# A change to a kernel

A Trainium2 kernel in raw Bass. Each change is traced through the code before it is run; then its result is given, and at the end why.

## The inputs

From the reference program:

~~~python
kernel_name = 'mk_gnn_resnorm_d1_gnn_r64_184bc8'
_drawn_inputs = setup_inputs
def setup_inputs(seed: int=0):
    np.random.seed(seed)
    _w = jnp.asarray
    def _rec_inputs():
        import jax
        import jax.numpy as jnp
        _gk = jax.random.key(seed)
        x = -0.0003713 + 1 * jax.random.normal(jax.random.fold_in(_gk, 1), (50000, 256), jnp.float32)
        src = jax.random.randint(jax.random.fold_in(_gk, 2), (25000,), 0, 50000, jnp.int32)
        dst = jnp.minimum((50000 * jax.random.uniform(jax.random.fold_in(_gk, 3), (25000,)) ** 2.0).astype(jnp.int32), 49999)
        _o = jnp.argsort(dst, stable=True)
        src = src[_o]
        dst = dst[_o]
        return (x, src, dst)
    x, src, dst = _rec_inputs()
    def _L0_gnn_setup():
        import jax, jax.numpy as jnp
        import numpy as np
        N = 50000
        E = 500000
        D = 256
        key = jax.random.key(seed)
        ks = jax.random.split(key, 12)
        s = 0.02
        x = jax.random.normal(ks[0], (N, D), dtype=jnp.float32)
        edge_index = jax.random.randint(ks[1], (2, E), 0, N, dtype=jnp.int64)
        W1 = jax.random.normal(ks[2], (D, 2 * D), dtype=jnp.float32) * s
        b1 = jax.random.normal(ks[3], (D,), dtype=jnp.float32) * s
        W2 = jax.random.normal(ks[4], (D, D), dtype=jnp.float32) * s
        b2 = jax.random.normal(ks[5], (D,), dtype=jnp.float32) * s
        w_ih = jax.random.normal(ks[6], (3 * D, D), dtype=jnp.float32) * s
        w_hh = jax.random.normal(ks[7], (3 * D, D), dtype=jnp.float32) * s
        b_ih = jax.random.normal(ks[8], (3 * D,), dtype=jnp.float32) * s
        b_hh = jax.random.normal(ks[9], (3 * D,), dtype=jnp.float32) * s
        gamma = jnp.ones((D,), dtype=jnp.float32)
        beta = jnp.zeros((D,), dtype=jnp.float32)
        return {'x': x, 'edge_index': edge_index, 'W1': W1, 'b1': b1, 'W2': W2, 'b2': b2, 'w_ih': w_ih, 'w_hh': w_hh, 'b_ih': b_ih, 'b_hh': b_hh, 'gamma': gamma, 'beta': beta}
    _L0_gnn_all = _L0_gnn_setup()
    _L0_gnn_in = {k: v for k, v in _L0_gnn_all.items() if k in ('W1', 'b1', 'W2', 'b2', 'w_ih', 'w_hh', 'b_ih', 'b_hh', 'gamma', 'beta')}
    del _L0_gnn_all
    return {'x': x, 'src': src, 'dst': dst, 'L0_gnn_W1': _L0_gnn_in['W1'], 'L0_gnn_b1': _L0_gnn_in['b1'], 'L0_gnn_W2': _L0_gnn_in['W2'], 'L0_gnn_b2': _L0_gnn_in['b2'], 'L0_gnn_w_ih': _L0_gnn_in['w_ih'], 'L0_gnn_w_hh': _L0_gnn_in['w_hh'], 'L0_gnn_b_ih': _L0_gnn_in['b_ih'], 'L0_gnn_b_hh': _L0_gnn_in['b_hh'], 'L0_gnn_gamma': _L0_gnn_in['gamma'], 'L0_gnn_beta': _L0_gnn_in['beta']}
def setup_inputs(seed=0):
    import zlib
    import numpy as np
    out = dict(_drawn_inputs(seed))
    spreads = {'L0_gnn_gamma': (1.0, 0.2), 'L0_gnn_beta': (0.0, 0.1)}
    factors = {'L0_gnn_W1': 7.12,
     'L0_gnn_b1': 8.0,
     'L0_gnn_W2': 6.92,
     'L0_gnn_b2': 8.0,
     'L0_gnn_w_ih': 6.696,
     'L0_gnn_b_ih': 5.35,
     'L0_gnn_b_hh': 8.0}
    for name, (base, spread) in spreads.items():
        noise = np.random.default_rng([zlib.crc32(name.encode()), seed]).standard_normal(out[name].shape)
        drawn = base * np.exp(spread * noise) if base else spread * noise
        out[name] = jnp.asarray(drawn.astype(out[name].dtype))
    for name, factor in factors.items():
        out[name] = (out[name] * factor).astype(out[name].dtype)
    return out
~~~

## The kernel

This version passes the check below. Parts that the changes do not touch are left out, as marked.

~~~python
from contextlib import ExitStack
import numpy as np
import concourse.bass as bass
from concourse import mybir
P = 128
D = 256
KC = D // P
G3 = 3 * D
NODES = 50000
EDGES = 25000
BLOCKS = 392
PAIRS = BLOCKS // 2
NODES_PAD = BLOCKS * P
TILES = 196
EDGES_PAD = TILES * P
QUAD = 4
SPAN = QUAD * P
LAG = 2 * QUAD
QU = 4
# ... lines 20 to 28 stand in the diff
EMPTY = float(1 << 20)
T_LOW = 8
CODE_EXP = 127 + 10 - 24
EPS_LN = 1e-5
EPS_CNT = 1e-8
C_IDENT, C_FROM, C_IOTA = 0, P, 2 * P
C_BLOCK = 3 * P
C_CODE = C_BLOCK + BLOCKS
C_PART = C_CODE + TILES
C_SLOT = C_PART + 1
C_ALL = C_SLOT + P
def constants():
    c = np.zeros((P, C_ALL), np.float32)
# ... lines 42 to 51 left out
def gnn_layer(nc, x, xt, src, dst, w1t, b1, w2, b2, wiht, whht, bih, bhh, gamma, beta, consts, out):
    f32, f32r, i32 = mybir.dt.float32, mybir.dt.float32r, mybir.dt.int32
    fp16 = mybir.dt.float16
    ACT, ALU = mybir.ActivationFunctionType, mybir.AluOpType
    ctx = ExitStack()
    with ctx:
        def sb(name, shape, dt=f32, until=ctx):
            return until.enter_context(nc.sbuf_tensor(name, shape, dt))
        def sem(name):
            return ctx.enter_context(nc.semaphore(name))
        def sems(name, n):
            return [sem(f"{name}{i}") for i in range(n)]
        messages = nc.dram_tensor("messages", [EDGES_PAD, ROW], f32, kind="Internal").ap()
        sums = [nc.dram_tensor(f"sums{h}", [PAIRS * P, ROW], f32, kind="Internal").ap() for h in range(2)]
        tile_blocks = nc.dram_tensor("tile_blocks", [TILES, P], fp16, kind="Internal").ap()
        counts = nc.dram_tensor("counts", [2, BLOCKS * P], f32, kind="Internal").ap()
        cst = sb("cst", [P, C_ALL])
        ident = cst[:, C_IDENT:C_IDENT + P]
        from_here, every, iota = (sb(n, [P, P], fp16) for n in ("from_here", "every", "iota"))
        slots = sb("slots", [P, P], fp16)
        blocks = sb("blocks", [P, BLOCKS], fp16)
        iota1 = sb("iota1", [P, P])
        srci, dsti = sb("srci", [P, TILES], i32), sb("dsti", [P, TILES], i32)
        blkf, locf, ranks = (sb(n, [P, TILES]) for n in ("blkf", "locf", "ranks"))
        slot_row = sb("slot_row", [P, BLOCKS], i32)
        slot_used = sb("slot_used", [P, BLOCKS])
        rcount = sb("rcount", [P, BLOCKS])
        whh = sb("whh", [P, KC, G3])
        wxh, wxl = sb("wxh", [P, KC, G3], f32r), sb("wxl", [P, KC, G3], f32r)
        bias_hn = sb("bias_hn", [P, D], f32r)
        bias_rows = sb("bias_rows", [P, ROW], f32r)
        ones = sb("ones", [P, P], f32r)
        gammab, betab = sb("gammab", [P, D]), sb("betab", [P, 2 * D])
# ... lines 85 to 90 stand in the diff
        before, put = sb("before", [P, ROW], f32r, until=early), sb("put", [P, ROW], f32r, until=early)
        total = sb("total", [P, 2, G3], until=early)
        bias_c, bias_gate = sb("bias_c", [P, G3], until=early), sb("bias_gate", [P, G3], until=early)
# ... lines 94 to 103 stand in the diff
        src_now, dst_now = sb("src_now", [P, 2, XE], i32, until=early), sb("dst_now", [P, 2, XE], i32, until=early)
# ... lines 105 to 112 stand in the diff
        w2s, b2s = sb("w2s", [P, KC, D], until=setup), sb("b2s", [P, KC], until=setup)
        b2b = sb("b2b", [P, KC, P], until=setup)
        wih = sb("wih", [P, KC, G3], until=setup)
        parity, place, pairi, loci = (sb(n, [P, TILES], i32, until=setup) for n in ("parity", "place", "pairi", "loci"))
        blkt = sb("blkt", [P, 2, P], fp16, until=setup)
        pairf, parityf = sb("pairf", [P, TILES], until=setup), sb("parityf", [P, TILES], until=setup)
        setup.close()
        msg = sb("msg", [P, EU, ROW], f32r, until=early)
        early.close()
        xs, xts = sb("xs", [P, QU, 2 * D]), sb("xts", [P, QU, 2 * D])
# ... lines 123 to 129 stand in the diff
        xh, xl = sb("xh", [P, QU, D], f32r), sb("xl", [P, QU, D], f32r)
        st1, ag1 = sb("st1", [P, QU, 2, 6]), sb("ag1", [P, QU, 2, 2])
        usum, nm2, sq2 = (sb(n, [P, QU, 2]) for n in ("usum", "nm2", "sq2"))
        ve1, ve2, rs1, rs2, nmr = (sb(n, [P, QU, 2]) for n in ("ve1", "ve2", "rs1", "rs2", "nmr"))
        uu, yy = sb("uu", [P, QU, 2 * D]), sb("yy", [P, QU, 2 * D])
        pn = [ctx.enter_context(nc.psum_tensor(f"banks{i}", [P, 2, 2, 512], f32)) for i in range(2)]
        pe_t, p_cum = pn[0][:, 0, 0, :], pn[0][:, 0, 1, :]
        p_tab, p_cnt = pn[0][:, 1, 0, :], pn[0][:, 1, 1, :]
        p_hid, p_g = pn[1][:, 0, :, :], pn[1][:, 1, :, :]
        ld_e, ld_c, ld_w1, ld_w = sem("ld_e"), sem("ld_c"), sem("ld_w1"), sem("ld_w")
        idx_ready, w1_hi, w1_ready = sem("idx_ready"), sem("w1_hi"), sem("w1_ready")
        wx_hi, wx_lo = sem("wx_hi"), sem("wx_lo")
        b2_ready, wc_mm, wc_hi, wc_lo = sem("b2_ready"), sem("wc_mm"), sem("wc_hi"), sem("wc_lo")
        rb_mm, rb_cp, rb_step, rb_ready = sem("rb_mm"), sem("rb_cp"), sem("rb_step"), sem("rb_ready")
        cn_ready, cn_mm, cn_cp, cn_put = sem("cn_ready"), sem("cn_mm"), sem("cn_cp"), sem("cn_put")
        idx_now = sem("idx_now")
        got_src, got_dst, e_stored = sems("got_src", XE), sems("got_dst", XE), sems("e_stored", EU)
        e_xt, e_hi, e_lo = sem("e_xt"), sem("e_hi"), sem("e_lo")
        e_hid, e_sil, e_sh, e_sl = sems("e_hid", KC), sems("e_sil", KC), sems("e_sh", KC), sems("e_sl", KC)
        e_g, e_gh, e_gl, e_loc = sems("e_g", 2), sems("e_gh", 2), sems("e_gl", 2), sem("e_loc")
        e_oh, e_cum, e_rank, e_one, e_tab = (sem(n) for n in ("e_oh", "e_cum", "e_rank", "e_one", "e_tab"))
        bt_mm, bt_cp, bt_put, e_later, e_slot = sem("bt_mm"), sem("bt_cp"), sem("bt_put"), sem("e_later"), sem("e_slot")
# ... lines 152 to 158 stand in the diff
        v_idx, v_got, v_one, v_sum, v_prev = (sem(n) for n in ("v_idx", "v_got", "v_one", "v_sum", "v_prev"))
# ... lines 160 to 166 stand in the diff
            if not isinstance(value, int) or value > 0:
                eng.wait_ge(s, value)
        def need_apart(eng, passed, s, value):
            need(eng, s, value)
            eng.sem_inc(passed)
        def slot(g, u):
            return g * 8 + u
# ... lines 174 to 177 left out
        def has_tile(g, u):
            return not isinstance(g, int) or 0 <= slot(g, u) < TILES
        def has_quad(g, u):
            return not isinstance(g, int) or 0 <= quad(g, u) < TILES // QUAD
        EDGE_SLOTS = TILES + LAG
        EDGE_HEAD = 12
        def edge_slots(eng, part, first=0, also=None):
            for n in range(first, EDGE_HEAD):
# ... lines 186 to 195 left out
        def nth(q, u):
            return (q if isinstance(q, int) else q - u) // QU + (0 if isinstance(q, int) else u // QU)
        def duo(q, u):
            return q // 2 + 1 if isinstance(q, int) else (q - u) // 2 + u // 2 + 1
        def node_turns(eng, parts, first, last):
            def step(q, u):
                for part, lag in parts:
                    if not isinstance(q, int) or 0 <= q + lag < PAIRS:
                        part(q + lag, (u + lag) % QU)
            head = QU * (-(min(lag for _, lag in parts) // QU) + 1)
            tail = PAIRS - QU * -(-max(lag for _, lag in parts) // QU)
            for q in range(first, head):
                step(q, q % QU)
            with eng.Fori(head // QU, tail // QU) as g:
                for u in range(QU):
                    step(g * QU + u, u)
            for q in range(tail, PAIRS + last):
                step(q, q % QU)
# ... lines 214 to 223 left out
        def _(sp):
            sp.dma_start(srci[:, :], src.rearrange("(p t) -> p t", p=P)).then_inc(ld_e, 16)
            sp.dma_start(dsti[:, :], dst.rearrange("(p t) -> p t", p=P)).then_inc(ld_e, 16)
            sp.dma_start(cst[:, :], consts).then_inc(ld_c, 16)
# ... lines 228 to 247 left out
            def load_near(g, u):
                if u % QUAD == 0 and has_quad(*ago(g, u, -QUAD)):
# ... lines 250 to 252 left out
                    sp.dma_start(near[:, side, :], rows.to_broadcast([P, SPAN])).then_inc(got_near[side], 16)
            def store_messages(g, u):
                g, u = ago(g, u, LAG)
                if has_tile(g, u):
# ... lines 257 to 259 left out
                    sp.wait_ge(e_loc, t + 1)
                    sp.dma_start(messages[bass.ds(t * P, P), :], msg[:, u % EU, :].bitcast(f32))\
                        .then_inc(e_stored[u % EU], 16)
# ... lines 263 to 270 left out
            with sp.If(n_levels > 1):
                sp.wait_ge(cn_put, 16 * len(CHUNKS))
                sp.sem_inc(v_cn)
                sp.wait_ge(v_zero, 4)
                for c in range(len(CHUNKS)):
                    store_counts(sp, c)
                with sp.Fori(0, PAIRS) as q:
                    for h in range(2):
                        sp.wait_ge(v_init, q * 2 + (h + 1))
                        sp.dma_start(sums[h][bass.ds(q * P, P), :], put[:, :].bitcast(f32)).then_inc(v_put, 16)
                        need_apart(sp, sp_passed, v_put, q * 32 + (16 * h + 16))
                sp.wait_ge(cn_put, 32 * len(CHUNKS))
                with sp.Fori(0, n_levels) as lv:
                    with sp.Fori(0, PAIRS) as q:
                        for h in range(2):
                            n = lv * BLOCKS + q * 2 + h
                            sp.dma_start(before[:, :].bitcast(f32), sums[h][bass.ds(q * P, P), :]).then_inc(v_prev, 16)
                            need_apart(sp, sp_passed, v_add, n + 1)
                            sp.dma_start(sums[h][bass.ds(q * P, P), :], put[:, :].bitcast(f32)).then_inc(v_put, 16)
                            need_apart(sp, sp_passed, v_put, n * 16 + 16 * (BLOCKS + 1))
# ... lines 291 to 299 stand in the diff
                need(sp, S["n_mm"], q - QU + 1)
                sp.dma_start(xts[:, u, :], xt[bass.ds(q * P, P), :]).then_inc(got_xt[u], 16)
            def load_rows(q, u):
                need(sp, S["n_diff"], q - QU + 1)
                need(sp, S["n_xb"], q - QU + 1)
                sp.dma_start(xs[:, u, :], x_pairs[bass.ds(q * P, P), :]).then_inc(got_x[u], 16)
            def store_y(q, u):
# ... lines 307 to 314 stand in the diff
            nc.gpsimd.indirect_dma_start(
                out=dst_tile, out_offset=None, in_=rows,
                in_offset=bass.IndirectOffsetOnAxis(ap=table, axis=0),
                bounds_check=bound, oob_is_err=False).then_inc(done, 16)
        @block.gpsimd
        def _(pool):
            last_row = pool.to_reg(EDGES_PAD - 1)
            pool.wait_ge(ld_e, 32)
            def gather_edges(t0, turn_no, side):
                if not isinstance(turn_no, int) or turn_no >= 2:
                    for u in range(XE):
                        pool.wait_ge(got_dst[u], 16 * (turn_no - 1))
                nc.gpsimd.tensor_copy(src_now[:, side, :], srci[:, bass.ds(t0, XE)]).then_inc(idx_now, 1)
                nc.gpsimd.tensor_copy(dst_now[:, side, :], dsti[:, bass.ds(t0, XE)]).then_inc(idx_now, 1)
                pool.wait_ge(idx_now, 2 * turn_no + 2)
                for u in range(XE):
                    need_apart(pool, pool_passed, e_xt, t0 + (u - XE + 1))
                    gather(xsrc[:, u, :], src_now[:, side, u:u + 1], x, got_src[u])
                    gather(xdst[:, u, :], dst_now[:, side, u:u + 1], x, got_dst[u])
# ... lines 334 to 339 stand in the diff
            pool.wait_ge(rb_ready, 2)
            for m in range(KC):
                pool.wait_ge(e_hid[m], TILES // QUAD)
                pool.wait_ge(e_sl[m], TILES // QUAD)
            for u in range(QU // 2, QU):
                for h in range(2):
                    nc.gpsimd.tensor_copy(mg[:, u, h, :], bias_rows[:, :].bitcast(f32)).then_inc(mg_zero, 1)
            pool.wait_ge(tab_ready, 1)
            pool.wait_ge(mg_zero, 2 * QU)
            for u in range(EU):
                pool.wait_ge(e_stored[u], 16 * (TILES // EU))
# ... lines 351 to 362 stand in the diff
                        if summed:
                            nc.gpsimd.dma_start(to, sums[h][bass.ds(q * P, P), :])\
                                .then_inc(got_m[2 * u + h], 16)
                        else:
                            gather(to, rows_now[:, 2 * u + h:2 * u + h + 1], messages, got_m[2 * u + h], last_row)
                def x_lo(q, u):
                    if not isinstance(q, int) or q >= 5:
                        pool.wait_ge(S["n_tg"], q - 3)
                    pool.wait_ge(S["n_xh"], q + 1)
                    need(pool, S["n_mm"], q - QU + 1)
                    nc.gpsimd.tensor_tensor(out=xl[:, u, :], in0=xts[:, u, D:2 * D], in1=xh[:, u, :].bitcast(f32),
                                            op=ALU.subtract).then_inc(S["n_xl"], 1)
                def add_beta(q, u):
                    need(pool, S["n_u"], q - QU + 1)
                    pool.wait_ge(got_x[u], 16 * (nth(q, u) + 1))
                    nc.gpsimd.tensor_tensor(out=xb[:, u, :], in0=xs[:, u, :], in1=betab[:, :], op=ALU.add)\
                        .then_inc(S["n_xb"], 1)
# ... lines 380 to 387 left out
                def inv_std2(q, u):
                    if u % 2 == 1:
                        pool.wait_ge(S["n_v2"], q + 1)
                        need(pool, S["n_y"], q - QU + 1)
# ... lines 392 to 395 left out
                node_turns(pool, ((inv_std1, -2), (inv_std2, -5), (x_lo, 1), (add_beta, -2), (gather_rows, 4), (copy_rows, 5)), first=-5, last=5)
# ... lines 397 to 399 left out
            with pool.If(n_levels > 1):
                with pool.Fori(0, n_levels) as lv:
                    with pool.Fori(0, BLOCKS) as b:
                        n = lv * BLOCKS + b
                        pool.wait_ge(v_rows, lv + 1)
                        pool.wait_ge(v_sum, n + 1)
                        nc.gpsimd.tensor_copy(rows_now[:, 0:1], slot_row[:, bass.ds(b, 1)]).then_inc(v_idx, 1)
# ... lines 407 to 413 stand in the diff
        @block.scalar
        def _(act):
            act.wait_ge(ld_w1, 16)
# ... lines 417 to 420 left out
            def edge_hi(g, u):
                t, k = slot(g, u), quad(g, u)
                act.wait_ge(e_xt, t + 1)
                need(act, e_hid[1], k - 1)
                nc.scalar.activation(eh[:, u // QUAD, :, (u % QUAD) * P:(u % QUAD + 1) * P],
                                     pe_t.rearrange("p (c e) -> p c e", c=2 * KC), ACT.Copy).then_inc(e_hi, 1)
            def edge_silu(g, u):
# ... lines 428 to 431 left out
                need(act, e_sl[m], k)
# ... lines 433 to 436 left out
            def edge_message_hi(g, u, part):
# ... lines 438 to 441 left out
                nc.scalar.activation(msg[:, u % EU, n0:n1], p_g[:, part, 0:n1 - n0], ACT.Copy).then_inc(e_gh[part], 1)
# ... lines 443 to 462 left out
            nc.scalar.activation(bias_c[:, 2 * D:G3], p_hid[:, 1, 0:D], ACT.Copy).then_inc(rb_cp, 1)
            def tail(n):
# ... lines 465 to 469 left out
                if n >= TILES + 4:
                    k = n - TILES - 4
                    nc.scalar.activation(mg[:, k // 2, k % 2, :], bias_rows[:, :].bitcast(f32), ACT.Copy).then_inc(mg_zero, 1)
# ... lines 473 to 486 left out
            def x_hi(q, u):
                act.wait_ge(got_xt[u], 16 * (nth(q, u) + 1))
                need(act, S["n_mm"], q - QU + 1)
                nc.scalar.activation(xh[:, u, :], xts[:, u, D:2 * D], ACT.Copy).then_inc(S["n_xh"], 1)
            def gates(q, u, h):
                act.wait_ge(S[f"n_g{h}"], q + 1)
                need(act, S["n_zd"], q - 1)
                nc.scalar.activation(rz[:, u % 2, h, :], pn[u % 2][:, h, 0, :], ACT.Sigmoid).then_inc(S[f"n_rz{h}"], 1)
# ... lines 495 to 498 left out
            def mean_scale(q, u):
                for h in range(2):
                    act.wait_ge(S[f"n_sg{h}"], q + 1)
# ... lines 502 to 504 left out
            def tanh(q, u):
                act.wait_ge(S["n_npre"], q + 1)
                need(act, S["n_xn"], q - 1)
                nc.scalar.activation(nt[:, u % 2, :], npre[:, u % 2, :], ACT.Tanh).then_inc(S["n_tanh"], 1)
            def last_norm(q, u):
                act.wait_ge(S["n_nmr"], q + 1)
                need(act, n_stored[u], 16 * nth(q, u))
                for h in range(2):
                    last = nc.scalar.activation(yy[:, u, h * D:(h + 1) * D], uu[:, u, h * D:(h + 1) * D],
                                                ACT.Identity, bias=nmr[:, u, h:h + 1], scale=rs2[:, u, h:h + 1])
                last.then_inc(S["n_y"], 1)
            def squares(q, u):
                act.wait_ge(S["n_nm2"], q + 1)
                need(act, S["n_v2"], q - QU + 1)
                for h in range(2):
                    last = nc.scalar.activation(xn[:, u, h * D:(h + 1) * D], uu[:, u, h * D:(h + 1) * D], ACT.Square,
                                                bias=nm2[:, u, h:h + 1], accum_out=sq2[:, u, h:h + 1])
                last.then_inc(S["n_sq2"], 1)
# ... lines 523 to 525 left out
        def _(dve):
            dve.wait_ge(ld_e, 32)
            dve.wait_ge(ld_c, 16)
            nc.vector.tensor_copy(from_here[:, :], cst[:, C_FROM:C_FROM + P]).then_inc(idx_ready, 1)
            nc.vector.memset(every[:, :], 1.0).then_inc(idx_ready, 1)
            nc.vector.tensor_copy(iota[:, :], cst[:, C_IOTA:C_IOTA + P]).then_inc(idx_ready, 1)
            nc.vector.tensor_copy(slots[:, :], cst[:, C_SLOT:C_SLOT + P]).then_inc(idx_ready, 1)
            nc.vector.tensor_copy(blocks[:, :], cst[:, C_BLOCK:C_BLOCK + BLOCKS]).then_inc(idx_ready, 1)
            nc.vector.tensor_scalar(iota1[:, :], cst[:, C_IOTA:C_IOTA + P], 1.0, None, ALU.add).then_inc(idx_ready, 1)
# ... lines 535 to 544 left out
            nc.vector.scalar_tensor_tensor(out=blkf[:, :], in0=pairf[:, :], scalar=2.0, in1=parityf[:, :],
                                           op0=ALU.mult, op1=ALU.add).then_inc(idx_ready, 1)
            nc.vector.tensor_scalar(locf[:, :], loci[:, :], 1.0, None, ALU.add).then_inc(idx_ready, 1)
# ... lines 548 to 569 left out
            def edge_later(g, u):
                t, side = slot(g, u), u // QUAD
                dve.wait_ge(got_near[side], 16 * (quad(g, u) // 2 + 1) if isinstance(g, int) else 16 * (g + 1))
# ... lines 573 to 576 left out
            def edge_one_hots(g, u):
# ... lines 578 to 583 left out
                nc.vector.tensor_scalar(ohl[:, u % 2, :], iota[:, :], 1.0, locf[:, bass.ds(t, 1)],
                                        ALU.add, ALU.is_equal).then_inc(e_one, 1)
                dve.wait_ge(e_slot, t + 1)
                nc.vector.tensor_scalar(oha[:, u % 2, :], slots[:, :], ranks[:, bass.ds(t, 1)],
                                        cst[:, bass.ds(C_CODE + t, 1)], ALU.is_equal, ALU.mult).then_inc(e_one, 1)
            def edge_silu_lo(g, u):
# ... lines 590 to 594 left out
                need(dve, e_g[1], k * QUAD - QUAD)
                nc.vector.tensor_tensor(sill[:, side, m, :], sil[:, m, :], silh[:, side, m, :].bitcast(f32),
                                        ALU.subtract).then_inc(e_sl[m], 1)
            def edge_message_lo(g, u, part):
                t = slot(g, u)
                n0, n1 = ((0, 2 * D), (2 * D, G3))[part]
                dve.wait_ge(e_gh[part], t + 1)
                nc.vector.tensor_tensor(msg[:, u % EU, HALF + n0:HALF + n1], p_g[:, part, 0:n1 - n0],
# ... lines 603 to 609 stand in the diff
                    edge_rank(g, u)
                    edge_one_hots(g, u)
                    edge_lo(g, u)
                    if has_tile(*ago(g, u, -1)):
# ... lines 614 to 640 left out
            def table_fields(step):
                nc.vector.tensor_scalar(slot_used[:, :], p_tab[:, 0:BLOCKS], 0.0, None, ALU.is_gt).then_inc(step, 1)
                nc.vector.tensor_scalar(empty, p_tab[:, 0:BLOCKS], 0.0, EMPTY, ALU.is_equal, ALU.mult).then_inc(step, 1)
# ... lines 644 to 648 left out
            def table_rows(step, n, done):
                dve.wait_ge(step, n + 5)
                nc.vector.tensor_scalar(first_row, high, float(-CODE_EXP), float(T_LOW * P), ALU.add, ALU.mult)\
                    .then_inc(step, 1)
                nc.vector.scalar_tensor_tensor(out=row, in0=low, scalar=float(P), in1=place_,
                                               op0=ALU.mult, op1=ALU.add).then_inc(step, 1)
# ... lines 655 to 659 left out
            hn_all, c_lo, c_hi = total[:, 0, 2 * D:G3], total[:, 1, :], put[:, 0:G3]
            b_hi, b_lo = before[:, 0:D], before[:, D:2 * D].bitcast(f32)
            def bias_step(n):
                if n == QUAD:
                    nc.vector.memset(bias_rows[:, :].bitcast(f32), 0.0).then_inc(rb_step, 1)
# ... lines 665 to 672 stand in the diff
                    nc.vector.tensor_tensor(b_lo, hn_all, b_hi.bitcast(f32), ALU.subtract).then_inc(rb_step, 1)
                if n == QUAD + 2:
                    dve.wait_ge(rb_cp, 2)
                    nc.vector.tensor_scalar(c_lo, bias_c[:, :], ident[:, SLOTS:SLOTS + 1], None, ALU.mult).then_inc(rb_step, 1)
# ... lines 677 to 683 stand in the diff
                    nc.vector.scalar_tensor_tensor(out=bias_hn[:, :], in0=b_hi.bitcast(f32), scalar=ident[:, 0:1],
                                                   in1=b_lo, op0=ALU.mult, op1=ALU.add).then_inc(rb_ready, 1)
                if n == QUAD + 4:
                    dve.wait_ge(rb_step, 7)
                    nc.vector.tensor_copy(c_hi, c_lo).then_inc(rb_step, 1)
                if n == QUAD + 5:
                    dve.wait_ge(rb_step, 8)
                    nc.vector.tensor_copy(bias_rows[:, 0:G3], c_hi.bitcast(f32)).then_inc(rb_step, 1)
                if n == QUAD + 6:
                    dve.wait_ge(rb_step, 9)
                    nc.vector.tensor_tensor(bias_rows[:, HALF:HALF + G3], c_lo, c_hi.bitcast(f32), ALU.subtract)\
                        .then_inc(rb_ready, 1)
            def tail(n):
# ... lines 697 to 705 left out
                if n == TILES + 3:
                    table_rows(t_step, 0, tab_ready)
                if n == TILES + 4:
# ... lines 709 to 713 left out
                    nc.vector.tensor_scalar(levi[:, :], levf[:, :], 521.0, 65536.0, ALU.mult, ALU.add).then_inc(lv_top, 1)
# ... lines 715 to 719 left out
            edge_slots(dve, edge_slot, first=QUAD, also=tail)
            dve.wait_ge(lv_ready, 1)
            n_levels = dve.value_load(levels[0:1, 0:1], min_val=1, max_val=MAX_LEVELS)
# ... lines 723 to 729 stand in the diff
                        last = nc.vector.tensor_scalar(count_rows[:, c, r, :], cst[:, C_IOTA:C_IOTA + P], float(SLOTS + r),
                                                       None, ALU.is_equal)
                    last.then_inc(v_zero, 1)
                def first_sums(b, stored):
                    need(dve, v_put, stored)
                    nc.vector.tensor_scalar(total[:, 0, :], bias_c[:, :], edges_of[:, bass.ds(b, 1)], None, ALU.mult)\
                        .then_inc(v_acc, 1)
                    dve.wait_ge(v_acc, b * 3 + 1)
                    nc.vector.scalar_tensor_tensor(out=total[:, 1, :], in0=bias_gate[:, :],
                                                   scalar=at_least_1[:, bass.ds(b, 1)], in1=total[:, 0, :],
                                                   op0=ALU.mult, op1=ALU.add).then_inc(v_acc, 1)
                    dve.wait_ge(v_acc, b * 3 + 2)
                    nc.vector.tensor_copy(put[:, 0:G3], total[:, 1, :]).then_inc(v_acc, 1)
                    dve.wait_ge(v_acc, b * 3 + 3)
                    nc.vector.tensor_tensor(put[:, HALF:HALF + G3], total[:, 1, :], put[:, 0:G3].bitcast(f32),
# ... lines 745 to 748 left out
                with dve.Fori(0, n_levels) as lv:
                    with dve.Fori(0, TILES) as t:
                        dve.wait_ge(v_tab, lv * TILES + t + 1)
                        nc.vector.tensor_scalar(ohb[:, 0, :], blocks[:, :], blkf[:, bass.ds(t, 1)], None,
                                                ALU.is_equal).then_inc(v_oh, 1)
                        nc.vector.tensor_scalar(oha[:, 0, :], slots[:, :], ranks[:, bass.ds(t, 1)],
                                                cst[:, bass.ds(C_CODE + t, 1)], ALU.is_equal, ALU.mult)\
# ... lines 756 to 758 left out
                    table_rows(v_step, lv * (TABLE_STEPS + 1), v_rows)
                    nc.vector.tensor_scalar(ranks[:, :], ranks[:, :], float(-SLOTS), None, ALU.add).then_inc(v_step, 1)
                    need_apart(dve, dve_passed, v_step, (lv + 1) * (TABLE_STEPS + 1))
# ... lines 762 to 770 stand in the diff
                        nc.vector.tensor_tensor(total[:, 0, :], sums_now, before[:, 0:G3].bitcast(f32), ALU.add)\
                            .then_inc(v_acc, 1)
                        dve.wait_ge(v_acc, n * 3 + (3 * BLOCKS + 1))
                        nc.vector.tensor_tensor(total[:, 1, :], total[:, 0, :], before[:, HALF:HALF + G3].bitcast(f32),
                                                ALU.add).then_inc(v_acc, 1)
                        dve.wait_ge(v_acc, n * 3 + (3 * BLOCKS + 2))
                        nc.vector.tensor_copy(put[:, 0:G3], total[:, 1, :]).then_inc(v_acc, 1)
# ... lines 778 to 793 stand in the diff
                dve.wait_ge(S["n_mm"], q + 1)
                nc.vector.tensor_tensor(rhn[:, u % 2, :, :], rz[:, u % 2, :, 0:D], pn[u % 2][:, :, 1, D:2 * D], ALU.mult)\
                    .then_inc(S["n_rhn"], 1)
            def n_input(q, u):
                dve.wait_ge(S["n_rhn"], q + 1)
                need(dve, S["n_tanh"], q - 1)
                nc.vector.tensor_tensor(npre[:, u % 2, :].rearrange("p (h d) -> p h d", h=2), rhn[:, u % 2, :, :],
                                        pn[u % 2][:, :, 1, 0:D], ALU.add).then_inc(S["n_npre"], 1)
            def subtract_n(q, u):
                dve.wait_ge(S["n_tanh"], q + 1)
                dve.wait_ge(got_x[u], 16 * (nth(q, u) + 1))
                nc.vector.tensor_tensor(diff[:, u % 2, :], xs[:, u, :], nt[:, u % 2, :], ALU.subtract)\
                    .then_inc(S["n_diff"], 1)
            def z_diff(q, u):
                dve.wait_ge(S["n_diff"], q + 1)
                nc.vector.tensor_tensor(zd[:, u % 2, :].rearrange("p (h d) -> p h d", h=2), rz[:, u % 2, :, D:2 * D],
                                        diff[:, u % 2, :].rearrange("p (h d) -> p h d", h=2), ALU.mult)\
                    .then_inc(S["n_zd"], 1)
            def x_new(q, u):
                dve.wait_ge(S["n_zd"], q + 1)
                need(dve, S["n_sq2"], q - QU + 1)
                nc.vector.tensor_tensor(xn[:, u, :], zd[:, u % 2, :], nt[:, u % 2, :], ALU.add).then_inc(S["n_xn"], 1)
            def scale_gamma(q, u):
                dve.wait_ge(S["n_a1"], q + 1)
                for h in range(2):
                    last = nc.vector.scalar_tensor_tensor(
                        out=tg[:, u % 2, h * D:(h + 1) * D], in0=xn[:, u, h * D:(h + 1) * D],
                        scalar=ag1[:, u, h, 0:1], in1=gammab[:, :], op0=ALU.subtract, op1=ALU.mult)
                last.then_inc(S["n_tg"], 1)
            def residual(q, u):
                dve.wait_ge(S["n_tg"], q + 1)
                dve.wait_ge(S["n_r1"], duo(q, u))
                dve.wait_ge(S["n_xb"], q + 1)
                need(dve, S["n_y"], q - QU + 1)
                for h in range(2):
                    last = nc.vector.scalar_tensor_tensor(
# ... lines 830 to 832 left out
                last.then_inc(S["n_u"], 1)
            def minus_mean(q, u):
                dve.wait_ge(S["n_u"], q + 1)
                need(dve, S["n_nmr"], q - QU + 1)
                nc.vector.tensor_scalar(nm2[:, u, :], usum[:, u, :], -1.0 / D, None, ALU.mult).then_inc(S["n_nm2"], 1)
# ... lines 838 to 841 left out
            def shift(q, u):
                dve.wait_ge(S["n_r2"], duo(q, u))
                need(dve, S["n_y"], q - QU + 1)
                nc.vector.tensor_tensor(nmr[:, u, :], nm2[:, u, :], rs2[:, u, :], ALU.mult).then_inc(S["n_nmr"], 1)
            def stats1(q, u):
                dve.wait_ge(S["n_xn"], q + 1)
                for h in range(2):
                    last = nc.vector.bn_stats(st1[:, u, h, :], xn[:, u, h * D:(h + 1) * D])
                last.then_inc(S["n_s1"], 1)
            def aggregate1(q, u):
                need_apart(dve, dve_passed, S["n_s1"], q + 1)
                for h in range(2):
                    last = nc.vector.bn_aggr(ag1[:, u, h, :], st1[:, u, h, :])
                last.then_inc(S["n_a1"], 1)
            def var_eps1(q, u):
                if u % 2 == 1:
                    dve.wait_ge(S["n_a1"], q + 1)
# ... lines 859 to 865 stand in the diff
            def mm(out_, lhsT, rhs, start, stop, skip=False):
                return nc.tensor.matmul(out_, lhsT, rhs, start=start, stop=stop, skip_group_check=skip)
            pe.wait_ge(ld_c, 16)
            pe.wait_ge(idx_ready, N_IDX)
            nc.tensor.transpose(p_g[:, 0, 0:P], blkf[:, 0:P], ident)
            nc.tensor.transpose(p_g[0:TILES - P, 0, P:2 * P], blkf[:, P:TILES], ident).then_inc(bt_mm, 1)
            def edge_transpose(g, u):
                t, nth_ = slot(g, u), quad(g, u) + 1
                pe.wait_ge(got_src[u % XE], 16 * nth_)
                pe.wait_ge(got_dst[u % XE], 16 * nth_)
                need(pe, e_lo, t)
                for c in range(2 * KC):
                    tile = (xsrc if c < KC else xdst)[:, u % XE, (c % KC) * P:(c % KC + 1) * P]
                    last = nc.tensor.transpose(pe_t[:, c * P:(c + 1) * P], tile, ident)
                last.then_inc(e_xt, 1)
            def edge_counted(g, u, first=False):
                pe.wait_ge(e_oh, slot(g, u) + 1)
                need(pe, e_rank, slot(g, u))
                mm(p_cum[:, 0:BLOCKS], every[:, :], ohb[:, u % 2, :], first, True, True).then_inc(e_cum, 1)
            def edge_table(g, u, first=False):
# ... lines 886 to 888 left out
                mm(p_tab[:, 0:BLOCKS], oha[:, u % 2, :], ohb[:, u % 2, :], first, True, True).then_inc(e_tab, 1)
            def edge_hidden(g, u):
# ... lines 891 to 897 left out
                for c in range(c0, c0 + KC):
# ... lines 899 to 901 left out
                    last = mm(o, wl, eh[:, side, c, :], False, c == 2 * KC - 1, True)
                if c0 == KC:
                    last.then_inc(e_hid[m], 1)
            def edge_project(g, u):
# ... lines 906 to 909 left out
                for part, (n0, n1) in enumerate(((0, 2 * D), (2 * D, G3))):
                    need(pe, e_gl[part], t)
                    o = p_g[:, part, 0:n1 - n0]
                    for m in range(KC):
# ... lines 914 to 916 left out
                        last = mm(o, l, wsh[:, m, n0:n1], False, m == KC - 1, True)
                    last.then_inc(e_g[part], 1)
# ... lines 919 to 933 left out
            for i in range(KC):
                for c, (n0, n1) in enumerate(((0, 2 * D), (2 * D, G3))):
                    for o in range(KC):
                        last = mm((p_hid, p_g)[i][:, c, 0:n1 - n0], w2s[:, o, i * P:(i + 1) * P], wih[:, o, n0:n1],
                                  o == 0, o == KC - 1)
                last.then_inc(wc_mm, 1)
            pe.wait_ge(b2_ready, KC)
            pe.wait_ge(wc_lo, 2)
            for c, (n0, n1) in enumerate(((0, 2 * D), (2 * D, G3))):
                for o in range(KC):
                    last = mm(p_hid[:, c, 0:n1 - n0], b2b[:, o, :], wih[:, o, n0:n1], o == 0, o == KC - 1)
            last.then_inc(rb_mm, 1)
# ... lines 946 to 948 left out
            def tail(n):
                if n == TILES + 3:
                    pe.wait_ge(lv_top, 1)
                    mm(p_cum[0:1, 0:P], top[:, :], ident, True, True).then_inc(lv_row, 1)
                if n == TILES + 4:
                    pe.wait_ge(cn_ready, 2)
                    pe.wait_ge(tab_ready, 1)
                    for of, bank in ((edges_of, p_cnt), (at_least_1, p_tab)):
                        for c, (b0, b1) in enumerate(CHUNKS):
                            last = nc.tensor.transpose(bank[0:b1 - b0, c * P:(c + 1) * P], of[:, b0:b1], ident)
                        last.then_inc(cn_mm, 1)
            edge_slots(pe, edge_slot, first=QUAD, also=tail)
            pe.wait_ge(rb_ready, 2)
            def segment_products(h, set_, one_hots, rows):
                for part, (n0, n1) in enumerate(((0, 2 * D), (2 * D, G3))):
                    o = set_[:, h, part, 0:n1 - n0]
                    mm(o, one_hots, rows[:, n0:n1], True, False, True)
                    last = mm(o, one_hots, rows[:, HALF + n0:HALF + n1], False, True, True)
                return last
# ... lines 968 to 973 left out
            with pe.If(n_levels > 1):
                pe.sem_inc(v_tab)
                pe.sem_inc(v_sum)
                with pe.Fori(0, n_levels) as lv:
                    def level_tile(t, first):
                        pe.wait_ge(v_oh, (lv * TILES + t) * 2 + 2)
                        mm(p_tab[:, 0:BLOCKS], oha[:, 0, :], ohb[:, 0, :], first, True, True).then_inc(v_tab, 1)
                    level_tile(0, True)
                    with pe.Fori(1, TILES) as t:
# ... lines 983 to 995 stand in the diff
                else:
                    pe.wait_ge(S["n_xl"], q + 1)
                pe.wait_ge(S[f"n_sc{h}"], q + 1)
                o = pn[u % 2]
                def with_x(to, n0, n1):
                    for c in range(KC):
                        if h == 0:
                            last = mm(to, xts[:, u, c * P:(c + 1) * P], whh[:, c, n0:n1], False, c == KC - 1, True)
                        else:
# ... lines 1005 to 1007 left out
                            last = mm(to, lo, wxh[:, c, n0:n1], False, c == KC - 1, True)
                    return last
                with_x(o[:, h, 0, :], 0, 2 * D).then_inc(S[f"n_g{h}"], 1)
                mm(o[:, h, 1, D:2 * D], ones[:, :], bias_hn[:, :], False, False, True)
                return with_x(o[:, h, 1, D:2 * D], 2 * D, G3)
            def products0(q, u):
                node_products(q, u, 0)
            def products1(q, u):
                node_products(q, u, 1).then_inc(S["n_mm"], 1)
# ... lines 1017 to 1045 left out
~~~

## The check

Each version is built for the chip and then run in the instruction-level simulator with its race detector on. The run must end, and the outputs must be finite and agree with the reference within bounds. A version can fail by a data race, a semaphore race, a deadlock, NaN or inf, wrong values, a read of memory that it has not written, or a refusal by the build. The simulator fills memory that was never written with NaN and refuses most reads of bytes that still belong to an earlier tile.

## Change 1, to the kernel above

~~~diff
--- before.py
+++ after.py
@@ -20,9 +20,9 @@
 TURNS = PAIRS // QU
 XE = 4
 EU = 4
-LOC = G3
-HALF = G3 + 4
-ROW = 2 * HALF
+HALF = G3
+HOT = 2 * G3
+ROW = HOT + P
 SLOTS = P - 2
 NEVER = -32000.0
 MAX_LEVELS = 200
@@ -85,6 +85,7 @@
         warm = sb("warm", [P, 1])
         rows_now = sb("rows_now", [P, 2 * QU], i32)
         halves = sb("halves", [P, 4])
+        zeros = sb("zeros", [P, 2, P])
         top, levf, levi = sb("top", [P, 1]), sb("levf", [1, 1]), sb("levi", [1, 1], i32)
         levels = sb("levels", [1, 1], i32)
         early = ExitStack()
@@ -94,10 +95,13 @@
         edges_of, at_least_1 = sb("edges_of", [P, BLOCKS], until=early), sb("at_least_1", [P, BLOCKS], until=early)
         count_rows = sb("count_rows", [P, 4, 2, P], until=early)
         slot_bits, slot_parts = sb("slot_bits", [P, 3, BLOCKS], i32, until=early), sb("slot_parts", [P, 4, BLOCKS], until=early)
+        oh_level = sb("oh_level", [P, P], f32r, until=early)
         eh, el = (sb(n, [P, 2, 2 * KC, SPAN], f32r, until=early) for n in ("eh", "el"))
         sil = sb("sil", [P, KC, SPAN], until=early)
         w1h, w1l = (sb(n, [P, 2 * KC, D], f32r, until=early) for n in ("w1h", "w1l"))
         xsrc, xdst = (sb(n, [P, XE, D], until=early) for n in ("xsrc", "xdst"))
+        near = sb("near", [P, 2, SPAN], fp16, until=early)
+        same = sb("same", [P, P], fp16, until=early)
         silh, sill = (sb(n, [P, 2, KC, SPAN], f32r, until=early) for n in ("silh", "sill"))
         wsh, wsl = sb("wsh", [P, KC, G3], f32r, until=early), sb("wsl", [P, KC, G3], f32r, until=early)
         b1s = sb("b1s", [P, KC], until=early)
@@ -105,8 +109,6 @@
         ohb, oha = sb("ohb", [P, 2, BLOCKS], fp16, until=early), sb("oha", [P, 2, P], fp16, until=early)
         ohl = sb("ohl", [P, 2, P], fp16, until=early)
         up_to_tile, later = sb("up_to_tile", [P, 2], until=early), sb("later", [P, 2], until=early)
-        near = sb("near", [P, 2, SPAN], fp16, until=early)
-        same = sb("same", [P, P], fp16, until=early)
         picked = sb("picked", [P, BLOCKS], fp16, until=early)
         setup = ExitStack()
         stage = sb("stage", [P, 2 * KC, D], until=setup)
@@ -123,7 +125,6 @@
         xb, xn = sb("xb", [P, QU, 2 * D]), sb("xn", [P, QU, 2 * D])
         nt, diff, zd = (sb(n, [P, 2, 2 * D]) for n in ("nt", "diff", "zd"))
         mg = sb("mg", [P, QU, 2, ROW], f32r)
-        oh = sb("oh", [P, QU, 2, P], f32r)
         rz = sb("rz", [P, 2, 2, 2 * D])
         rhn, npre = sb("rhn", [P, 2, 2, D]), sb("npre", [P, 2, 2 * D])
         tg = sb("tg", [P, 2, 2 * D])
@@ -152,7 +153,7 @@
         got_near = sems("got_near", 2)
         pool_passed, dve_passed, sp_passed = sem("pool_passed"), sem("dve_passed"), sem("sp_passed")
         t_step, tab_ready, rc_step, rc_ready = sem("t_step"), sem("tab_ready"), sem("rc_step"), sem("rc_ready")
-        node_const, mg_zero = sem("node_const"), sem("mg_zero")
+        node_const, mg_zero, zeros_ready = sem("node_const"), sem("mg_zero"), sem("zeros_ready")
         lv_top, lv_row, lv_ready = sem("lv_top"), sem("lv_row"), sem("lv_ready")
         v_init, v_cn = sem("v_init"), sem("v_cn")
         v_zero, v_oh, v_tab, v_step, v_rows = (sem(n) for n in ("v_zero", "v_oh", "v_tab", "v_step", "v_rows"))
@@ -160,7 +161,7 @@
         v_acc, v_add, v_put, v_done = (sem(n) for n in ("v_acc", "v_add", "v_put", "v_done"))
         got_c = sems("got_c", QU)
         got_x, got_xt, got_m, n_stored = sems("got_x", QU), sems("got_xt", QU), sems("got_m", 2 * QU), sems("n_stored", QU)
-        names = ("n_oh n_sg0 n_sg1 n_sc0 n_sc1 n_g0 n_g1 n_mm n_rz0 n_rz1 n_rhn n_npre n_tanh n_diff n_xb n_zd n_xn"
+        names = ("n_sg0 n_sg1 n_sc0 n_sc1 n_g0 n_g1 n_mm n_rz0 n_rz1 n_rhn n_npre n_tanh n_diff n_xb n_zd n_xn"
                  " n_xh n_xl n_s1 n_a1 n_v1 n_r1 n_tg n_u n_nm2 n_sq2 n_v2 n_r2 n_nmr n_y").split()
         S = {n: sem(n) for n in names}
         def need(eng, s, value):
@@ -291,9 +292,12 @@
                 sp.sem_inc(v_done)
             x_pairs = x.rearrange("(r h) d -> r (h d)", h=2)
             out_pairs = out.rearrange("(r h) d -> r (h d)", h=2)
-            def load_counts(q, u):
-                need(sp, S["n_sg1"], q - QU + 1)
-                sp.dma_start(oh[SLOTS:P, u, :, :].bitcast(f32),
+            def load_one_hots(q, u):
+                if not isinstance(q, int) or q >= QU:
+                    for h in range(2):
+                        sp.wait_ge(S[f"n_sg{h}"], q - QU + 1)
+                    sp.dma_start(mg[0:SLOTS, u, :, HOT:ROW].bitcast(f32), zeros[0:SLOTS, :, :]).then_inc(got_c[u], 16)
+                sp.dma_start(mg[SLOTS:P, u, :, HOT:ROW].bitcast(f32),
                              counts[:, bass.ds(q * (2 * P), 2 * P)].rearrange("r (h l) -> r h l", h=2)).then_inc(got_c[u], 16)
             def load_x(q, u):
                 need(sp, S["n_xl"], q - QU + 1)
@@ -307,8 +311,9 @@
                 sp.wait_ge(S["n_y"], q + 1)
                 sp.dma_start(out_pairs[bass.ds(q * P, P), :], yy[:, u, :]).then_inc(n_stored[u], 16)
             sp.wait_ge(cn_put, 16 * len(CHUNKS))
-            sp.wait_ge(tab_ready, 1)
-            node_turns(sp, ((store_y, -8), (load_counts, 3), (load_x, 3), (load_rows, 2)), first=-4, last=8)
+            sp.wait_ge(mg_zero, 2 * QU)
+            sp.wait_ge(zeros_ready, 1)
+            node_turns(sp, ((load_one_hots, 4), (store_y, -8), (load_x, 3), (load_rows, 2)), first=-4, last=8)
             for s in range(QU):
                 sp.wait_ge(n_stored[s], 16 * TURNS)
         def gather(dst_tile, table, rows, done, bound=None):
@@ -334,6 +339,7 @@
             E_TURNS = TILES // XE
             gather_edges(0, 0, 0)
             nc.gpsimd.memset(halves[:, :], -0.5).then_inc(node_const, 1)
+            nc.gpsimd.memset(zeros[:, :, :], 0.0).then_inc(zeros_ready, 1)
             with pool.Fori(0, E_TURNS // 2) as g:
                 for side in range(2):
                     gather_edges((g * 2 + (side + 1)) * XE, g * 2 + (side + 1), (side + 1) % 2)
@@ -351,12 +357,15 @@
             def node_stage(summed):
                 def copy_rows(q, u):
                     if u % 2 == 0 and not summed:
-                        need(pool, S["n_oh"], q - QU + 2)
+                        if not isinstance(q, int) or q >= QU:
+                            for v in range(4):
+                                pool.wait_ge(got_m[2 * u + v], 16 * nth(q, u))
                         nc.gpsimd.tensor_copy(rows_now[:, 2 * u:2 * u + 4], slot_row[:, bass.ds(2 * q, 4)])\
                             .then_inc(idx_now, 1)
                 def gather_rows(q, u):
                     if u % 2 == 0 and not summed:
                         pool.wait_ge(idx_now, 2 * E_TURNS + duo(q, u))
+                    pool.wait_ge(got_c[u], 32 * nth(q, u) + 16)
                     for h in range(2):
                         to = mg[:, u, h, :].bitcast(f32)
                         need_apart(pool, pool_passed, S[f"n_sg{h}"], q - QU + 1)
@@ -407,7 +416,6 @@
                         need_apart(pool, pool_passed, v_idx, n + 1)
                         gather(mg[:, 0, 0, :].bitcast(f32), rows_now[:, 0:1], messages, v_got, last_row)
                 pool.wait_ge(v_done, 1)
-                pool.wait_ge(tab_ready, 2)
                 node_stage(True)
             with pool.Else():
                 node_stage(False)
@@ -603,7 +611,8 @@
                                         msg[:, u % EU, n0:n1].bitcast(f32), ALU.subtract).then_inc(e_gl[part], 1)
             def edge_local(g, u):
                 need(dve, e_stored[u % EU], 16 * quad(g, u))
-                nc.vector.tensor_copy(msg[:, u % EU, LOC:LOC + 1], locf[:, bass.ds(slot(g, u), 1)]).then_inc(e_loc, 1)
+                nc.vector.tensor_scalar(msg[:, u % EU, HOT:ROW], iota1[:, :], locf[:, bass.ds(slot(g, u), 1)], None,
+                                        ALU.is_equal).then_inc(e_loc, 1)
             def edge_slot(g, u):
                 here = has_tile(g, u)
                 if here:
@@ -665,8 +674,6 @@
                     nc.vector.tensor_copy(b_hi, hn_all).then_inc(rb_step, 1)
                 if n == QUAD + 1:
                     dve.wait_ge(rb_mm, 1)
-                    nc.vector.memset(msg[:, :, LOC:HALF].bitcast(f32), 0.0).then_inc(node_const, 1)
-                    nc.vector.memset(msg[:, :, HALF + G3:ROW].bitcast(f32), 0.0).then_inc(node_const, 1)
                     nc.vector.tensor_tensor(bias_gate[:, 0:2 * D], bias_gate[:, 0:2 * D], total[:, 0, 0:2 * D], ALU.add)\
                         .then_inc(rb_step, 1)
                     dve.wait_ge(rb_step, 2)
@@ -677,7 +684,7 @@
                     dve.wait_ge(rb_step, 4)
                     nc.vector.tensor_scalar(b_lo, b_lo, ident[:, 1:2], None, ALU.mult).then_inc(rb_step, 1)
                 if n == QUAD + 3:
-                    dve.wait_ge(node_const, 3)
+                    dve.wait_ge(node_const, 1)
                     dve.wait_ge(rb_step, 6)
                     nc.vector.scalar_tensor_tensor(out=c_lo, in0=bias_gate[:, :], scalar=ident[:, P - 1:P], in1=c_lo,
                                                    op0=ALU.mult, op1=ALU.add).then_inc(rb_step, 1)
@@ -723,7 +730,7 @@
             with dve.If(n_levels > 1):
                 nc.vector.memset(put[:, :].bitcast(f32), 0.0).then_inc(v_zero, 1)
                 dve.wait_ge(v_zero, 1)
-                nc.vector.tensor_copy(put[:, LOC:LOC + 1], cst[:, C_PART:C_PART + 1]).then_inc(v_zero, 1)
+                nc.vector.tensor_copy(put[:, HOT:ROW], ident).then_inc(v_zero, 1)
                 dve.wait_ge(v_cn, 1)
                 for r in range(2):
                     for c in range(len(CHUNKS)):
@@ -762,9 +769,8 @@
                     with dve.Fori(0, BLOCKS) as b:
                         n = lv * BLOCKS + b
                         dve.wait_ge(v_got, n * 16 + 16)
-                        nc.vector.tensor_scalar(oh[:, 0, 0, :], iota1[:, :], mg[:, 0, 0, LOC:LOC + 1].bitcast(f32),
-                                                slot_used[:, bass.ds(b, 1)], ALU.is_equal, ALU.mult)\
-                            .then_inc(v_one, 1)
+                        nc.vector.tensor_scalar(oh_level[:, :], mg[:, 0, 0, HOT:ROW].bitcast(f32),
+                                                slot_used[:, bass.ds(b, 1)], None, ALU.mult).then_inc(v_one, 1)
                         dve.wait_ge(v_sum, n + 2)
                         dve.wait_ge(v_prev, n * 16 + 16)
                         sums_now = pn[1][:, 0, :, :].rearrange("p k n -> p (k n)")[:, 0:G3]
@@ -778,16 +784,6 @@
                         dve.wait_ge(v_acc, n * 3 + (3 * BLOCKS + 3))
                         nc.vector.tensor_tensor(put[:, HALF:HALF + G3], total[:, 1, :], put[:, 0:G3].bitcast(f32),
                                                 ALU.subtract).then_inc(v_add, 1)
-                nc.vector.memset(slot_used[:, :], 1.0).then_inc(tab_ready, 1)
-                dve.wait_ge(tab_ready, 2)
-            def one_hot(q, u):
-                for h in range(2):
-                    need(dve, S[f"n_sg{h}"], q - QU + 1)
-                    dve.wait_ge(got_m[2 * u + h], 16 * (nth(q, u) + 1))
-                    last = nc.vector.tensor_scalar(oh[0:SLOTS, u, h, :], iota1[0:SLOTS, :],
-                                                   mg[0:SLOTS, u, h, LOC:LOC + 1].bitcast(f32),
-                                                   slot_used[0:SLOTS, bass.ds(q * 2 + h, 1)], ALU.is_equal, ALU.mult)
-                last.then_inc(S["n_oh"], 1)
             def gated_h(q, u):
                 dve.wait_ge(S["n_rz0"], q + 1)
                 dve.wait_ge(S["n_rz1"], q + 1)
@@ -859,7 +855,7 @@
                     nc.vector.tensor_scalar(ve1[:, u - 1:u + 1, :], ag1[:, u - 1:u + 1, :, 1], EPS_LN, None, ALU.add)\
                         .then_inc(S["n_v1"], 1)
             node_turns(dve, ((gated_h, -1), (aggregate1, -2), (n_input, -1), (shift, -7), (var_eps2, -5), (var_eps1, -2), (residual, -4), (minus_mean, -4),
-                             (subtract_n, -1), (z_diff, -1), (x_new, -1), (one_hot, 2), (scale_gamma, -3), (stats1, -1)),
+                             (subtract_n, -1), (z_diff, -1), (x_new, -1), (scale_gamma, -3), (stats1, -1)),
                        first=-2, last=7)
         @block.tensor
         def _(pe):
@@ -983,13 +979,12 @@
                         level_tile(t, False)
                     with pe.Fori(0, BLOCKS) as b:
                         pe.wait_ge(v_one, lv * BLOCKS + b + 1)
-                        segment_products(0, pn[1], oh[:, 0, 0, :], mg[:, 0, 0, :]).then_inc(v_sum, 1)
+                        segment_products(0, pn[1], oh_level[:, :], mg[:, 0, 0, :]).then_inc(v_sum, 1)
             def segment_sum(q, u):
-                pe.wait_ge(S["n_oh"], q + 1)
-                pe.wait_ge(got_c[u], 16 * (nth(q, u) + 1))
                 need(pe, S["n_npre"], q - 1)
                 for h in range(2):
-                    segment_products(h, pn[u % 2], oh[:, u, h, :], mg[:, u, h, :]).then_inc(S[f"n_sg{h}"], 1)
+                    pe.wait_ge(got_m[2 * u + h], 16 * (nth(q, u) + 1))
+                    segment_products(h, pn[u % 2], mg[:, u, h, HOT:ROW], mg[:, u, h, :]).then_inc(S[f"n_sg{h}"], 1)
             def node_products(q, u, h):
                 if h == 0:
                     pe.wait_ge(got_xt[u], 16 * (nth(q, u) + 1))
~~~

### Trace

1. Hunks in order:
 - Constants: `HALF` 772→768, new `HOT` 1536, `ROW` 1544→1664; `LOC` is gone.
 - Buffers: adds `zeros` and `oh_level`, moves `near` and `same` up, removes `oh`.
 - Semaphores: adds `zeros_ready`, removes `n_oh`.
 - sp: `load_counts` becomes `load_one_hots` at lag 4; the start waits change.
 - pool: `zeros` memset; `copy_rows` waits `got_m`; `gather_rows` waits `got_c`; the `tab_ready` 2 wait goes.
 - dve: `edge_local` writes a one-hot; two `msg` memsets go; `node_const` 3→1; `put` holds `ident`; `oh_level`; `one_hot` goes.
 - PE: `segment_sum` waits `got_m` and takes its lhsT from `mg`.

2. Space, in bytes per partition. Persistent tensors end at 46136. Early follows: `before`/`put` to 59448, `total` 65592, the biases 71736, `edges_of`/`at_least_1` 74872, `count_rows` 78968, slot tables 89944, `oh_level` 90456, `eh`/`el` 123224, `sil` 127320, `w1h`/`w1l` 135512, `xsrc`/`xdst` 143704, `near` 145752, `same` 146008, `silh`/`sill` 162392, `wsh`/`wsl` 174680, small ones to 178144. `msg` takes 4·1664·4 = 26624, ending at 204768. The Trainium skill's SBUF page gives about 208 KiB usable, 212992. It fits, with a little alignment to spare. Late tensors end near 190008.

3. Does `mg` now land on live early data? It runs 91192 to 144440. It covers `eh` through `xdst` and the first 736 bytes of `near`, but not `silh` at 146008. Pool fills u=2,3 (from 117816) after `e_hid[m]` and `e_sl[m]` reach 49. That closes `sil`, the w1 buffers and the x buffers. For `near`, quad 48 uses side 0. The last e_sl needs hidden products of tile 195, so `edge_lo(195)`, which follows `edge_one_hots(195)` on dve, and that consumes the later-result. The `near` reads therefore come first. The moved buffers are what keep `silh`, still read by `edge_project`, clear of `mg`.

4. Does `msg` hit setup data now that its memsets are gone? HOT of u=0 is 184288–184800 (`b2s`, `b2b`); of u=1 it is 190944–191456 (`wih`). The removed memset followed `dve.wait_ge(rb_mm, 1)`, and that wait remains. Had `edge_local` run earlier in the passing code, its column would have been erased, so it comes after that wait. `rb_mm` follows the last `b2b`/`wih` matmul.

5. Is every message column written? Hi is 0:768, lo 768:1536, HOT 1536:1664, with no gap. `edge_local` compares `iota1` (1..128) with `locf` (loc+1): one SBUF tensor input and a [P,1] scalar, legal for VectorE. `store_messages` still waits `e_loc`; its other waits are on omitted lines.

6. `node_const`: the two dve memsets supplied two of its three counts; the `halves` memset supplies the one now awaited. No other printed wait asks for 3. `mg_zero`: act gives k=0..3 for n=200..203, pool gives four, total 8 = `2 * QU`. `v_zero` still reaches 4: memset, copy, two count-row groups.

7. Empty slots: gathers skip out-of-range rows, so what one-hot remains there? For q<4, `mg` is a copy of `bias_rows`, whose HOT columns are zero from the full memset at n=QUAD. For q≥4, sp clears rows 0:126 from `zeros`, `[126,2,128]` on both sides. Rows 126 and 127 get counts and keep their biases. A stale finite message times zero is harmless. `zeros` is persistent, and sp waits `zeros_ready` before its first read.

8. `got_c[u]` values: turn 0 adds 16, each later turn 32. The pool wait is `32 * nth(q, u) + 16`: q=0 gives 16, q=4 gives 48, q=100 gives 816, q=195 (nth 48) gives 1552, exactly the total issued. The skill's DMA page warns that two DMAs sharing a semaphore can fill an intermediate count. Here the wait takes the full sum, and the next turn's pair is issued only after both `n_sg` counts, which follow this gather. The clear and the counts touch disjoint partitions.

9. Ordering around the `mg` row: sp waits `n_sg0` and `n_sg1` ≥ q-3, so PE has finished reading pair q-4. The clear lands, `got_c` releases pool, the gather lands, `got_m` releases PE. PE no longer waits `got_c`, but each half's gather is issued behind that wait.

10. `rows_now`: `copy_rows(4)` at step -1 overwrites columns 0:4. It waits `got_m[0..3]` ≥ 16, gathers issued at steps -4 and -3, so no self-wait. At q=6 it uses `got_m[4..7]`, issued at -2 and -1. `idx_now` reaches 98 from 49 edge turns, then one per copy, matching `duo`.

11. Loop edges. sp: min lag -8 gives head 12, max 4 gives tail 192; the last loop q is 195, the first step -4 loads q=0. dve: max lag -1 gives tail 196, and `shift` reaches 195 at step 202. Pool's lags are unchanged.

12. Can sp deadlock, now waiting `n_sg` ≥ q+1 at step q before `store_y(q-8)`? Segment q needs the gather from pool step q-4, whose `got_c` is from sp step q-4, and `n_npre` ≥ q-1, which is pair q-2. That pair needs `xts` from sp step q-5 and `x_lo` from pool step q-3. On dve before it, `residual(q-6)` needs `n_y` only to pair q-10. The exact act lags are omitted, but a last norm at q-7 needs the store of q-11, from sp step q-3. Nothing printed depends on sp step q.

13. PE used to wait for dve through `n_oh`; are PSUM readers finished before `segment_sum(0)`? `got_m` follows pool's `tab_ready`, all `e_stored` (hence `e_gl`), and `got_c`. sp's first `got_c` load follows `cn_put`, hence the copies out of `p_cnt` and `p_tab`. `p_cum` was last read for the level count that PE itself branches on. These close the banks. sp's dropped `tab_ready` wait is implied, since PE's `cn_mm` waits it.

14. Level path. `put[:, HOT:ROW]` is `ident`, untouched by writes to 0:768 and 768:1536, so each sum row carries its own unit column. Count rows hold the same units for 126 and 127. `oh_level` multiplies gathered HOT by `slot_used`, zeroing skipped rows. Its next write follows the `v_sum, n + 2` wait; the next gather into `mg` follows `v_sum, n + 1`. At the end `v_done` covers the last `v_put`, hence `v_add` and its reads, so the `slot_used` memset and `tab_ready` 2 have no remaining user.

15. Late aliases: `xs`/`xts` lie over `before`, `put` and `total`, and are loaded after `cn_put` or the level stage. `zd` covers `oh_level`, both written by dve after `v_sum`. `xl` lies over `wsl`, and pool has waited every `e_stored`.

16. No fault is met in the printed lines. The riskiest new access is the clearing DMA into `mg` HOT beside the gather. It is closed on one side by both `n_sg` waits and on the other by `pool.wait_ge(got_c[u], 32 * nth(q, u) + 16)`. The residual risk is in omitted waits and the close aliasing of `mg` and `near`. The forecast is a pass.

Verdict before the run: it passes the check (chance of passing: 85 in 100).

### Result

The version passed the check. It also gave the right result on a Trainium2 chip.

## Why change 1 passed

A near version failed with a data race:

~~~text
RaceCondition: Single-core race (core 0)
READ(silh) without proper synchronization with prior op WRITE(mg) which is Pool instruction #500, but this READ is only synchronized with Pool instructions through #488.
Prior Instruction I-904 :  PL TensorCopy out=[dt.float32r@mg_set+11648:[[13312, 128], [1, 1664]]] in=[dt.float32@bias_rows_set:[[1664, 128], [1, 1664]]]  update:S[mg_zero]++1
Current Instruction I-5804 :  PE Matmult wait:S[e_gl0]>=192 out=[dt.float32@banks1_set+1024:[[2048, 128], [1, 512]]] in=[dt.float32r@wsh_set:[[1536, 128], [1, 512]], dt.float32r@silh_set:[[2048, 128], [1, 128]]] start_tensor_calc=True stop_tensor_calc=False tile_size=(128, 128) tile_position=(0, 0) 
~~~

From that version to this one:

~~~diff
--- before.py
+++ after.py
@@ -96,8 +96,11 @@
         count_rows = sb("count_rows", [P, 4, 2, P], until=early)
         slot_bits, slot_parts = sb("slot_bits", [P, 3, BLOCKS], i32, until=early), sb("slot_parts", [P, 4, BLOCKS], until=early)
+        oh_level = sb("oh_level", [P, P], f32r, until=early)
         eh, el = (sb(n, [P, 2, 2 * KC, SPAN], f32r, until=early) for n in ("eh", "el"))
         sil = sb("sil", [P, KC, SPAN], until=early)
         w1h, w1l = (sb(n, [P, 2 * KC, D], f32r, until=early) for n in ("w1h", "w1l"))
         xsrc, xdst = (sb(n, [P, XE, D], until=early) for n in ("xsrc", "xdst"))
+        near = sb("near", [P, 2, SPAN], fp16, until=early)
+        same = sb("same", [P, P], fp16, until=early)
         silh, sill = (sb(n, [P, 2, KC, SPAN], f32r, until=early) for n in ("silh", "sill"))
         wsh, wsl = sb("wsh", [P, KC, G3], f32r, until=early), sb("wsl", [P, KC, G3], f32r, until=early)
@@ -107,7 +110,4 @@
         ohl = sb("ohl", [P, 2, P], fp16, until=early)
         up_to_tile, later = sb("up_to_tile", [P, 2], until=early), sb("later", [P, 2], until=early)
-        near = sb("near", [P, 2, SPAN], fp16, until=early)
-        same = sb("same", [P, P], fp16, until=early)
-        oh_level = sb("oh_level", [P, P], f32r, until=early)
         picked = sb("picked", [P, BLOCKS], fp16, until=early)
         setup = ExitStack()
~~~

`mg` grows with `ROW` and aliases freed early buffers. Counting the printed sizes, it spans bytes 91192 to 144440 per partition. Pool fills `u` 2 and 3 after `pool.wait_ge(e_hid[m], TILES // QUAD)` and `pool.wait_ge(e_sl[m], TILES // QUAD)`. Those waits show that hidden products are done and the activation's low part is written. They do not show that `edge_project` has read `silh`.

Placement protects `silh`. With `oh_level`, `near` and `same` allocated before it, it starts at 146008, past the end of `mg`. The overlap falls on the first 736 bytes of `near`, read earlier in the chain.

In the near version those three tensors (512, 2048 and 256 bytes) came later, so `silh` began at 143192 and lost 1248 bytes to `mg`: 312 columns of side 0, m 0. The message names exactly this. The write at `mg_set+11648` is 7·1664, so `u` 3, `h` 1. The read waits `S[e_gl0]>=192`, so it is tile 192, first of quad 48, on side 0. The message supplies the rule: the read was ordered with Pool only through #488, and the write was #500.

The trace in hindsight. The forecast was right. Step 3 decided it: it found that `mg` stops short of `silh` and that moving the buffers achieves this, which is the near version's fault. The byte totals, `got_c` values (816, 1552), `idx_now` 98 and loop edges recount correctly. Step 3 is thin on the scalar engine's fills of `u` 0 and 1 over `eh` and `el`; it closes only Pool's. Steps 3, 12 and 13 lean on omitted lines, and step 4 infers the order of `edge_local` from the old memset. The pass settles these doubts for the simulator; the separate chip run gave the right result.

To carry over. When a widened late tensor aliases freed buffers, recompute its end in bytes and check that the waits before its first write cover the last reader, not just the last writer, of each buffer it reaches.
